# Two cross-attention layers with feed-forward layers, the last with gated LoRA

A Trainium2 kernel in Tile, and a series of changes to it. Each change is traced through the code, then its result is given.

The kernel takes four batches of 256 rows through a latent cross-attention with 16 heads, a feed-forward layer with dequantised weights, a grouped-query cross-attention over context and own keys, and a feed-forward layer with gated LoRA. Each call of `slot` finishes the exponentials and the product of head `cur` while the scores of head `nxt` are issued, and `fill` runs queued work: every entry whose `last` slot has come, and other eligible entries while the budget `us` is positive. TensorE does matmuls and transposes into PSUM, ScalarE evacuates and takes exponentials, VectorE does maxima, subtractions, norms and the residual adds that read PSUM, GpSimd does the other adds into the residual tiles `xs`, and all DMAs are issued on `nc.sync`. Inside `manual_schedule` the listed engines keep the written order, while Tile generates the waits from tile accesses and hands out the `bufs` slots of each tag. After the four batches the gate weights are formed over all of them, and a last loop adds the LoRA term and the bias `b1` to the rows parked in the DRAM tile `held`.

## The inputs

The reference program's inputs, by name, type and shape:

~~~text
x: float32 [4, 256, 512]
ctx_4096: float32 [4, 1601, 512]
L0_xattn_Wq_d: float32 [512, 64]
L0_xattn_W_qk: float32 [64, 512]
L0_xattn_Wkv_d: float32 [512, 32]
L0_xattn_Wv_u: float32 [32, 512]
L0_ffn_weight_q: int32 [512, 512]
L0_ffn_scale: float32 [512, 4]
L0_ffn_zero_point: float32 [512, 4]
L0_ffn_bias: float32 [512]
L1_xattn_Wq: float32 [1536, 512]
L1_xattn_Wk: float32 [384, 512]
L1_xattn_Wv: float32 [384, 512]
L1_xattn_Wo: float32 [512, 1536]
L1_ffn_W: float32 [512, 512]
L1_ffn_b: float32 [512]
L1_ffn_A: float32 [512, 32]
L1_ffn_Bmat: float32 [32, 512]
L1_ffn_LiMEs: float32 [8, 32]
~~~

## The kernel

This version passes the check below.

~~~python
import math
from contextlib import ExitStack
import concourse.bass as bass
import concourse.tile as tile
from concourse import bass_isa, mybir
from concourse._compat import with_exitstack
from concourse.masks import make_identity
F32 = mybir.dt.float32
I32 = mybir.dt.int32
AF = mybir.ActivationFunctionType
ALU = mybir.AluOpType
AX = mybir.AxisListType
P = 128
B, T, D = 4, 256, 512
S = 1601
NQ = T // P
NC = D // P
NT = B * NQ
LN_EPS = 1e-5
H0, L0 = 16, 32
LQ = 64
H1, KV, HD = 16, 4, 96
G = H1 // KV
S1 = T + S
R, E = 32, 8
LORA_SCALE = 16.0 / R
GATE_EPS = 1e-6
def splits(n, size):
    return [(a, min(size, n - a)) for a in range(0, n, size)]
@with_exitstack
def xattn_ffn_x2_kernel(
    ctx: ExitStack,
    tc: tile.TileContext,
    x: bass.AP,
    ctxT: bass.AP,
    wq_d: bass.AP,
    w_qk: bass.AP,
    wkv_d: bass.AP,
    wv_u: bass.AP,
    w0qT: bass.AP,
    scaleT: bass.AP,
    zeroT: bass.AP,
    b0: bass.AP,
    wqT: bass.AP,
    wkT: bass.AP,
    wvT: bass.AP,
    woT: bass.AP,
    w1T: bass.AP,
    b1: bass.AP,
    a_lo: bass.AP,
    b_lo: bass.AP,
    limes: bass.AP,
    limesT: bass.AP,
    out: bass.AP,
):
    nc = tc.nc
    const = ctx.enter_context(tc.tile_pool(name="const", bufs=1))
    big = ctx.enter_context(tc.tile_pool(name="big", bufs=1))
    work = ctx.enter_context(tc.tile_pool(name="work", bufs=2))
    small = ctx.enter_context(tc.tile_pool(name="small", bufs=4))
    psum = ctx.enter_context(
        tc.tile_pool(name="psum", bufs=1, space=bass.MemoryType.PSUM)
    )
    def ptile(name):
        return work.tile([P, 512], F32, tag="p", bufs=2, name=name)
    def s_psum(name):
        return psum.tile([P, 4, T], F32, tag="s", bufs=2, name=name)
    def o_psum(name):
        return psum.tile([P, T], F32, tag="o", bufs=1, name=name)
    def m_psum(name):
        return psum.tile([P, 2, T], F32, tag="m", bufs=1, name=name)
    def aux_psum(name):
        return psum.tile([P, 512], F32, tag="aux", bufs=2, name=name)
    ident = const.tile([P, P], F32, name="ident")
    make_identity(nc, ident)
    neg_half = const.tile([P, NQ], F32, name="neg_half")
    nc.gpsimd.memset(neg_half, -0.5)
    xs = {}
    held = tc.dram_tile([NT * P, D], F32, name="held")
    def load_x(b):
        for q in range(NQ):
            t = b * NQ + q
            xs[t] = work.tile([P, D], F32, tag="x", bufs=2 * NQ, name=f"x_{t}")
            nc.sync.dma_start(out=xs[t], in_=x[t * P : (t + 1) * P, :])
    def load_ctx(b):
        t = big.tile([P, NC, S], F32, tag="ctxT", name=f"ctxT_{b}")
        for c in range(NC):
            nc.sync.dma_start(out=t[:, c, :], in_=ctxT[b, c * P : (c + 1) * P, :])
        return t
    load_x(0)
    wq_d_sb = const.tile([P, NC, 2, LQ], F32, name="wq_d_sb")
    for r in range(2):
        nc.sync.dma_start(
            out=wq_d_sb[:, :, r, :], in_=wq_d.rearrange("(c p) n -> p c n", p=P)
        )
    w_qk_sb = const.tile([P, H0 // 2, 4, L0], F32, name="w_qk_sb")
    for r in range(4):
        for k in range(2):
            nc.sync.dma_start(
                out=w_qk_sb[k * LQ : (k + 1) * LQ, :, r, :],
                in_=w_qk.rearrange("q (k h l) -> k q h l", k=2, l=L0)[k],
            )
    wkv_d_sb = const.tile([P, NC, L0], F32, name="wkv_d_sb")
    nc.sync.dma_start(out=wkv_d_sb, in_=wkv_d.rearrange("(c p) n -> p c n", p=P))
    first_ctx = load_ctx(0)
    wv_h = const.tile([P, H0, 33], F32, name="wv_h")
    nc.gpsimd.memset(wv_h, 0.0)
    for r in (0, 64):
        nc.sync.dma_start(
            out=wv_h[r : r + L0, :, 0:32], in_=wv_u.rearrange("l (h d) -> l h d", d=32)
        )
        nc.gpsimd.memset(wv_h[r + 32 : r + 33, :, 32:33], 1.0)
    b_rows = const.tile([R + 1, D], F32, name="b_rows")
    b0_sb = const.tile([P, D], F32, name="b0_sb")
    nc.sync.dma_start(out=b0_sb, in_=b0.to_broadcast([P, D]))
    w0_held = tc.dram_tile([P, NC * D], F32, name="w0_held")
    w0T = work.tile([P, NC, D], F32, tag="wl", bufs=1, name="w0T")
    for c in range(NC):
        raw = work.tile([P, 512], I32, tag="S", bufs=8, name=f"w0_raw_{c}")
        nc.sync.dma_start(out=raw, in_=w0qT[c * P : (c + 1) * P, :])
        zb = ptile(f"w0_zero_{c}")
        nc.sync.dma_start(out=zb, in_=zeroT[c : c + 1, :].to_broadcast([P, D]))
        sb = ptile(f"w0_scale_{c}")
        nc.sync.dma_start(out=sb, in_=scaleT[c : c + 1, :].to_broadcast([P, D]))
        wf = w0T[:, c, :]
        nc.vector.tensor_copy(wf, raw)
        nc.gpsimd.tensor_tensor(wf, wf, zb, ALU.subtract)
        nc.gpsimd.tensor_tensor(wf, wf, sb, ALU.mult)
    nc.sync.dma_start(out=w0_held, in_=w0T.rearrange("p c n -> p (c n)"))
    def load_weight(src, name):
        n = src.shape[1]
        k = src.shape[0] // P
        t = const.tile([P, k, n], F32, name=name)
        for c in range(k):
            nc.sync.dma_start(out=t[:, c, :], in_=src[c * P : (c + 1) * P, :])
        return t
    wvT_sb = load_weight(wvT, "wvT_sb")
    wkT_sb = load_weight(wkT, "wkT_sb")
    a_sb = const.tile([P, NC, R], F32, name="a_sb")
    nc.sync.dma_start(out=a_sb, in_=a_lo.rearrange("(c p) r -> p c r", p=P))
    nc.sync.dma_start(out=b_rows[0:R, :], in_=b_lo)
    nc.sync.dma_start(out=b_rows[R : R + 1, :], in_=b1)
    limesT_sb = const.tile([R, E], F32, name="limesT_sb")
    nc.sync.dma_start(out=limesT_sb, in_=limesT)
    limes_bd = const.tile([B * E, B, R], F32, name="limes_bd")
    nc.gpsimd.memset(limes_bd, 0.0)
    for b in range(B):
        nc.sync.dma_start(out=limes_bd[b * E : (b + 1) * E, b, :], in_=limes)
    zT = const.tile([R + 1, B * T], F32, name="zT")
    nc.gpsimd.memset(zT[R : R + 1, :], 1.0)
    gate = const.tile([P, 2, B, E], F32, name="gate")
    def ln_normal(b, name):
        mv = small.tile([P, NQ, 2], F32, tag="mv", bufs=2, name=f"mv_{name}")
        for q in range(NQ):
            st = small.tile([P, 6], F32, tag="st", bufs=2, name=f"st_{name}_{q}")
            nc.vector.bn_stats(st, xs[b * NQ + q])
            nc.vector.bn_aggr(mv[:, q, :], st)
        rstd = small.tile([P, NQ], F32, tag="rstd", bufs=2, name=f"rstd_{name}")
        nc.vector.tensor_scalar(rstd, mv[:, :, 1], LN_EPS, None, ALU.add)
        nc.gpsimd.tensor_tensor(rstd, rstd, neg_half, ALU.pow)
        xns = []
        for q in range(NQ):
            xn = ptile(f"xn_{name}_{q}")
            nc.vector.tensor_scalar(
                xn,
                xs[b * NQ + q],
                mv[:, q, 0:1],
                rstd[:, q : q + 1],
                ALU.subtract,
                ALU.mult,
            )
            xns.append(xn)
        return xns
    def ln_transposed(name, xns):
        xnT = work.tile([P, NC, T], F32, tag="xnT", bufs=2, name=f"xnT_{name}")
        for q in range(NQ):
            tp = aux_psum(f"xn_tp_{name}_{q}")
            for c in range(NC):
                nc.tensor.transpose(
                    tp[:, c * P : (c + 1) * P], xns[q][:, c * P : (c + 1) * P], ident
                )
            dst = xnT[:, :, q * P : (q + 1) * P]
            src = tp.rearrange("p (c t) -> p c t", c=NC)
            if q == 0:
                nc.scalar.copy(dst, src)
            else:
                nc.vector.tensor_copy(dst, src)
        return xnT
    FULL = S // P
    DUP = (FULL + 1) * P - S
    ctx_at = [t * P for t in range(FULL)] + [S - P]
    NK0 = FULL + 1
    NK1 = NK0 + NQ
    VW = HD + 1
    key_at = ctx_at + [S + q * P for q in range(NQ)]
    ORDER0 = [[0, 4, 1, 5], [2, 6, 3, 7], [8, 12, 9], [10, 11]]
    GROUPS0 = [len(o) for o in ORDER0]
    GROUPS1 = [4, 4, 4, 3]
    st8 = [dict() for _ in range(B)]
    st8[0]["w0"] = w0T
    def load_w0(b):
        if b:
            w = work.tile([P, NC, D], F32, tag="wl", bufs=1, name=f"w0T_{b}")
            nc.sync.dma_start(out=w.rearrange("p c n -> p (c n)"), in_=w0_held)
            st8[b]["w0"] = w
    def load_w1(b):
        w = work.tile([P, NC, D], F32, tag="wl", bufs=1, name=f"w1T_{b}")
        nc.sync.dma_start(out=w, in_=w1T.rearrange("(c p) n -> p c n", p=P))
        st8[b]["w1"] = w
    def l0_latents(b):
        cT = st8[b]["cT"]
        ps = aux_psum(f"ckv_ps_{b}")
        for s in range(4):
            for c in range(NC):
                for r in range(4):
                    t = 4 * s + r
                    if t < NK0:
                        nc.tensor.matmul(
                            ps[r * L0 : (r + 1) * L0, s * P : (s + 1) * P],
                            lhsT=wkv_d_sb[:, c, :],
                            rhs=cT[:, c, ctx_at[t] : ctx_at[t] + P],
                            start=(c == 0),
                            stop=(c == NC - 1),
                        )
        ckvT = work.tile([P, 4, P], F32, tag="ckvT", bufs=1, name=f"ckvT_{b}")
        flat = ckvT.rearrange("p s k -> p (s k)")
        nc.gpsimd.memset(ckvT[:, 3, :], 0.0)
        nc.scalar.copy(flat[:, : 3 * P], ps[:, : 3 * P])
        nc.scalar.copy(flat[0:L0, 3 * P :], ps[0:L0, 3 * P :])
        st8[b]["ckvT"] = ckvT
    def l0_latents_T(b):
        ckvT = st8[b]["ckvT"]
        ps = aux_psum(f"ckv_tp_{b}")
        for s in range(4):
            nc.tensor.transpose(ps[:, s * P : (s + 1) * P], ckvT[:, s, :], ident)
        ckv = work.tile([P, 16, 2, L0], F32, tag="ckv", bufs=1, name=f"ckv_{b}")
        nc.gpsimd.memset(ckv[:, :, 1, :], 1.0)
        nc.scalar.copy(ckv[:, :, 0, :], ps.rearrange("p (t l) -> p t l", l=L0))
        nc.gpsimd.memset(ckv[0:DUP, FULL, :, :], 0.0)
        st8[b]["ckv"] = ckv
    def l0_query_latent(b):
        xnT = ln_transposed(f"a0_{b}", st8[b]["xn"])
        ps = aux_psum(f"cq_ps_{b}")
        for c in range(NC):
            nc.tensor.matmul(
                ps[:, :T],
                lhsT=wq_d_sb[:, c, :, :].rearrange("p r n -> p (r n)"),
                rhs=xnT[:, c, :],
                start=(c == 0),
                stop=(c == NC - 1),
            )
        cqT = work.tile([P, T], F32, tag="cqT", bufs=1, name=f"cqT_{b}")
        nc.scalar.copy(cqT, ps[:, :T])
        st8[b]["cqT"] = cqT
    def l0_query(b, hg, i):
        if i == 0:
            st8[b]["q0", hg] = work.tile(
                [P, 4, T], F32, tag="q", bufs=2, name=f"q0_{b}_{hg}"
            )
        qr = st8[b]["q0", hg]
        ps = aux_psum(f"q0_ps_{b}_{hg}_{i}")
        for j in range(2):
            h = hg * 4 + i * 2 + j
            rows = slice(h // 8 * LQ, (h // 8 + 1) * LQ)
            nc.tensor.matmul(
                ps[:, j * T : (j + 1) * T],
                lhsT=w_qk_sb[rows, h % 8, :, :].rearrange("q r l -> q (r l)"),
                rhs=st8[b]["cqT"][rows, :],
                start=True,
                stop=True,
            )
        nc.scalar.copy(qr[:, 2 * i : 2 * i + 2, :].rearrange("p j t -> p (j t)"), ps)
    def l0_output(b, hg, q):
        ps = aux_psum(f"vu_ps_{b}_{hg}_{q}")
        for j in range(4):
            nc.tensor.matmul(
                ps[:, j * 33 : (j + 1) * 33],
                lhsT=st8[b]["oT0", hg * 4 + j][:, q * P : (q + 1) * P],
                rhs=wv_h[:, hg * 4 + j, :],
                start=True,
                stop=True,
            )
        ov = ps[:, : 4 * 33].rearrange("p (h d) -> p h d", h=4)
        den = small.tile([P, 4], F32, tag="den", bufs=2, name=f"den_{b}_{hg}_{q}")
        nc.vector.reciprocal(den, ov[:, :, 32])
        o = small.tile([P, 4, 32], F32, tag="o0", bufs=2, name=f"o0n_{b}_{hg}_{q}")
        nc.vector.tensor_tensor(
            o, ov[:, :, 0:32], den[:, :, None].to_broadcast([P, 4, 32]), ALU.mult
        )
        xt = xs[b * NQ + q][:, hg * P : (hg + 1) * P]
        nc.gpsimd.tensor_tensor(xt, xt, o.rearrange("p h d -> p (h d)"), ALU.add)
    def l0_bias(b):
        for q in range(NQ):
            xt = xs[b * NQ + q]
            nc.gpsimd.tensor_tensor(xt, xt, b0_sb, ALU.add)
    def linear(b, q, xnT, w, name):
        ps = aux_psum(f"{name}_{b}_{q}")
        for c in range(NC):
            nc.tensor.matmul(
                ps,
                lhsT=xnT[:, c, q * P : (q + 1) * P],
                rhs=w[:, c, :],
                start=(c == 0),
                stop=(c == NC - 1),
            )
        xt = xs[b * NQ + q]
        nc.vector.tensor_tensor(xt, xt, ps, ALU.add)
    def new_values(b):
        v = work.tile([P, NK1, KV, VW], F32, tag="v", bufs=1, name=f"v_{b}")
        nc.gpsimd.memset(v[:, :, :, HD:VW], 1.0)
        st8[b]["v"] = v
    def values(b, t, src, a):
        v = st8[b]["v"]
        ps = aux_psum(f"v_ps_{b}_{t}")
        for c in range(NC):
            nc.tensor.matmul(
                ps[:, : KV * HD],
                lhsT=src[:, c, a : a + P],
                rhs=wvT_sb[:, c, :],
                start=(c == 0),
                stop=(c == NC - 1),
            )
        nc.scalar.copy(
            v[:, t, :, 0:HD], ps[:, : KV * HD].rearrange("p (k d) -> p k d", k=KV)
        )
        if t == FULL:
            nc.gpsimd.memset(v[0:DUP, t, :, :], 0.0)
    def ctx_values(b, t):
        values(b, t, st8[b]["cT"], ctx_at[t])
    def keys(b, kv, src, a, w, at):
        if at == 0:
            st8[b]["kT", kv] = work.tile(
                [HD, S1], F32, tag="kT", bufs=2, name=f"kT_{b}_{kv}"
            )
        ps = aux_psum(f"k_ps_{b}_{kv}_{at}")
        for c in range(NC):
            nc.tensor.matmul(
                ps[:HD, :w],
                lhsT=wkT_sb[:, c, kv * HD : (kv + 1) * HD],
                rhs=src[:, c, a : a + w],
                start=(c == 0),
                stop=(c == NC - 1),
            )
        nc.scalar.copy(st8[b]["kT", kv][:, at : at + w], ps[:HD, :w])
    def ctx_keys(b, kv, a, w):
        keys(b, kv, st8[b]["cT"], a, w, a)
    def load_wq(b, kv):
        wq = work.tile([P, NC, G * HD], F32, tag="wq", bufs=1, name=f"wq_{b}_{kv}")
        nc.sync.dma_start(
            out=wq,
            in_=wqT.rearrange("(c p) n -> p c n", p=P)[
                :, :, kv * G * HD : (kv + 1) * G * HD
            ],
        )
        st8[b]["wq"] = wq
    def load_wo(b, kv):
        wo = work.tile([HD, G, D], F32, tag="wo", bufs=1, name=f"wo_{b}_{kv}")
        nc.sync.dma_start(
            out=wo,
            in_=woT[kv * G * HD : (kv + 1) * G * HD, :].rearrange(
                "(g d) n -> d g n", d=HD
            ),
        )
        st8[b]["wo"] = wo
    def l1_query(b, kv, i):
        if i == 0:
            st8[b]["q1", kv] = work.tile(
                [HD, G, T], F32, tag="q", bufs=2, name=f"q1_{b}_{kv}"
            )
        qT = st8[b]["q1", kv]
        ps = aux_psum(f"q1_ps_{b}_{kv}_{i}")
        for j in range(2):
            g = 2 * i + j
            for c in range(NC):
                nc.tensor.matmul(
                    ps[:HD, j * T : (j + 1) * T],
                    lhsT=st8[b]["wq"][:, c, g * HD : (g + 1) * HD],
                    rhs=st8[b]["xnT1"][:, c, :],
                    start=(c == 0),
                    stop=(c == NC - 1),
                )
        nc.scalar.copy(
            qT[:, 2 * i : 2 * i + 2, :].rearrange("p j t -> p (j t)"), ps[:HD, :]
        )
        if i == 1 and kv + 1 < KV:
            load_wq(b, kv + 1)
    def l1_normalise(b, kv):
        oT, sums = st8[b]["oT1", kv], st8[b]["sums", kv]
        nc.vector.reciprocal(sums, sums)
        for g in range(G):
            rb = small.tile([HD, T], F32, tag="rb", bufs=1, name=f"rb_{b}_{kv}_{g}")
            nc.gpsimd.partition_broadcast(rb, sums[32 * g : 32 * g + 1, :], HD)
            nc.gpsimd.tensor_tensor(oT[:, g, :], oT[:, g, :], rb, ALU.mult)
    def l1_output(b, kv, q):
        ps = aux_psum(f"wo_ps_{b}_{kv}_{q}")
        for g in range(G):
            nc.tensor.matmul(
                ps,
                lhsT=st8[b]["oT1", kv][:, g, q * P : (q + 1) * P],
                rhs=st8[b]["wo"][:, g, :],
                start=(g == 0),
                stop=(g == G - 1),
            )
        xt = xs[b * NQ + q]
        nc.vector.tensor_tensor(xt, xt, ps, ALU.add)
        if q == 1 and kv + 1 < KV:
            load_wo(b, kv + 1)
    def l1_gate(b):
        xnT = st8[b]["xnTf"]
        ps = aux_psum(f"z_ps_{b}")
        for c in range(NC):
            nc.tensor.matmul(
                ps[:R, :T],
                lhsT=a_sb[:, c, :],
                rhs=xnT[:, c, :],
                start=(c == 0),
                stop=(c == NC - 1),
            )
        nc.scalar.copy(zT[:R, b * T : (b + 1) * T], ps[:R, :T])
        ps = aux_psum(f"g_ps_{b}")
        for c in range(NC):
            nc.tensor.matmul(
                ps[:, :E],
                lhsT=xnT[:, c, 1:T:2],
                rhs=st8[b]["w1"][:, c, :E],
                start=(c == 0),
                stop=False,
            )
        nc.tensor.matmul(
            ps[:, :E],
            lhsT=zT[R : R + 1, 0:P],
            rhs=b_rows[R : R + 1, :E],
            start=False,
            stop=True,
        )
        nc.vector.tensor_copy(gate[:, 0, b, :], ps[:, :E])
    def l1_gate_delta(b):
        ps = aux_psum(f"d_ps_{b}")
        nc.tensor.matmul(
            ps[:, :E],
            lhsT=zT[:R, b * T + 1 : (b + 1) * T : 2],
            rhs=limesT_sb,
            start=True,
            stop=True,
        )
        nc.vector.tensor_copy(gate[:, 1, b, :], ps[:, :E])
    def hold(b):
        for t in range(b * NQ, (b + 1) * NQ):
            nc.sync.dma_start(out=held[t * P : (t + 1) * P, :], in_=xs[t])
    class Head:
        def copy(self, g, ps):
            n = self.groups[g]
            t = work.tile([P, 4, T], F32, tag="S", bufs=8, name=f"S{self.name}_{g}")
            nc.scalar.copy(t[:, :n, :], ps)
            self.tiles.append(t)
        def maxima(self, g):
            n, t = self.groups[g], self.tiles[g]
            if g == 0:
                self.mx = work.tile([P, 2, T], F32, tag="mx", bufs=2, name=f"mx{self.name}")
                nc.vector.tensor_tensor(self.mx, t[:, 0:2, :], t[:, 2:4, :], ALU.max)
                return
            for a, w in splits(n, 2):
                nc.vector.tensor_tensor(
                    self.mx[:, :w, :], self.mx[:, :w, :], t[:, a : a + w, :], ALU.max
                )
        def last_maximum(self):
            mx = self.mx
            nc.vector.tensor_tensor(mx[:, 0, :], mx[:, 0, :], mx[:, 1, :], ALU.max)
        def max_over_keys(self):
            self.mp = m_psum(f"m_ps{self.name}")
            for q in range(NQ):
                nc.tensor.transpose(
                    self.mp[:, 0, q * P : (q + 1) * P],
                    self.mx[:, 0, q * P : (q + 1) * P],
                    ident,
                )
            self.m = small.tile([P, NQ], F32, tag="m", bufs=2, name=f"m{self.name}")
            nc.vector.tensor_reduce(
                self.m,
                self.mp[:, 0, :].rearrange("p (q k) -> p q k", q=NQ),
                AX.X,
                ALU.max,
            )
        def spread_max(self):
            for q in range(NQ):
                nc.tensor.transpose(
                    self.mp[:, 1, q * P : (q + 1) * P],
                    self.m[:, q : q + 1].to_broadcast([P, P]),
                    ident,
                )
            self.mb = work.tile([P, T], F32, tag="mB", bufs=2, name=f"mB{self.name}")
            nc.vector.tensor_copy(self.mb, self.mp[:, 1, :])
        def subtract(self, g):
            n, t = self.groups[g], self.tiles[g]
            nc.vector.tensor_tensor(
                t[:, :n, :],
                t[:, :n, :],
                self.mb[:, None, :].to_broadcast([P, n, T]),
                ALU.subtract,
            )
        def weights(self, g):
            n, t = self.groups[g], self.tiles[g]
            nc.scalar.activation(t[:, :n, :], t[:, :n, :], AF.Exp, scale=self.scale)
    class Head0(Head):
        layer, groups, scale = 0, GROUPS0, 1.0 / math.sqrt(L0)
        steps = [[0, 1], [2, 3]]
        def __init__(self, b, h):
            self.b, self.h, self.name, self.tiles = b, h, f"0_{b}_{h}", []
        def scores(self, step):
            pss = [s_psum(f"s{self.name}_{g}") for g in self.steps[step]]
            qr = st8[self.b]["q0", self.h // 4]
            for s in (2 * step, 2 * step + 1):
                for r in range(4):
                    if 4 * s + r < NK0:
                        rows = slice(r * L0, (r + 1) * L0)
                        nc.tensor.matmul(
                            pss[r // 2][:, 2 * (r % 2) + s % 2, :],
                            lhsT=st8[self.b]["ckvT"][rows, s, :],
                            rhs=qr[rows, self.h % 4, :],
                            start=True,
                            stop=True,
                        )
            for g, ps in zip(self.steps[step], pss):
                self.copy(g, ps[:, 0:4:2, :] if g == 3 else ps[:, : self.groups[g], :])
        def product(self):
            po = o_psum(f"o{self.name}")
            run = [(t, g, i) for g, o in enumerate(ORDER0) for i, t in enumerate(o)]
            halves = [[r for r in run if r[0] % 2 == par] for par in range(2)]
            for k in range(len(halves[0])):
                for par in range(2):
                    if k < len(halves[par]):
                        t, g, i = halves[par][k]
                        nc.tensor.matmul(
                            po[64 * par : 64 * par + 64, :],
                            lhsT=st8[self.b]["ckv"][:, t, :, :].rearrange("p o l -> p (o l)"),
                            rhs=self.tiles[g][:, i, :],
                            start=(k == 0),
                            stop=(k == len(halves[par]) - 1),
                        )
            oT = work.tile([P, T], F32, tag="oT0", bufs=4, name=f"oT0{self.name}")
            nc.scalar.copy(oT, po)
            st8[self.b]["oT0", self.h] = oT
    class Head1(Head):
        layer, groups, scale = 1, GROUPS1, 1.0 / math.sqrt(HD)
        steps = [[0], [1], [2], [3]]
        def __init__(self, b, h):
            self.b, self.h, self.name, self.tiles = b, h, f"1_{b}_{h}", []
            self.kv, self.g = h // G, h % G
        def scores(self, step):
            ps = s_psum(f"s{self.name}_{step}")
            for i in range(self.groups[step]):
                a = key_at[4 * step + i]
                nc.tensor.matmul(
                    ps[:, i, :],
                    lhsT=st8[self.b]["kT", self.kv][:, a : a + P],
                    rhs=st8[self.b]["q1", self.kv][:, self.g, :],
                    start=True,
                    stop=True,
                )
            self.copy(step, ps[:, : self.groups[step], :])
        def product(self):
            b, kv, g = self.b, self.kv, self.g
            if g == 0:
                st8[b]["oT1", kv] = work.tile(
                    [HD, G, T], F32, tag="oT1", bufs=2, name=f"oT1_{b}_{kv}"
                )
                sums = work.tile([P, T], F32, tag="sums", bufs=2, name=f"sums_{b}_{kv}")
                nc.gpsimd.memset(sums, 1.0)
                st8[b]["sums", kv] = sums
            po = o_psum(f"o{self.name}")
            for t in range(NK1):
                nc.tensor.matmul(
                    po[:VW, :],
                    lhsT=st8[b]["v"][:, t, kv, :],
                    rhs=self.tiles[t // 4][:, t % 4, :],
                    start=(t == 0),
                    stop=(t == NK1 - 1),
                )
            nc.scalar.copy(st8[b]["oT1", kv][:, g, :], po[:HD, :])
            nc.scalar.copy(st8[b]["sums", kv][32 * g : 32 * g + 1, :], po[HD:VW, :])
    queue = []
    now = [0]
    def later(us, first, last, what, *args):
        queue.append((us, first, last, what, args))
    def fill(us):
        k = 0
        while k < len(queue):
            cost, first, last, what, args = queue[k]
            if last <= now[0] or (us > 0 and first <= now[0]):
                us -= cost
                queue.pop(k)
                what(*args)
            else:
                k += 1
    def slot(cur, nxt, before, after):
        ready = []
        def more(n):
            while nxt is not None and len(ready) < n and nxt.steps_done < len(nxt.steps):
                nxt.scores(nxt.steps_done)
                ready.extend(nxt.steps[nxt.steps_done])
                nxt.steps_done += 1
        more(2)
        cur.maxima(3)
        cur.last_maximum()
        cur.max_over_keys()
        if nxt is not None:
            nxt.maxima(0)
        if cur.layer == 1:
            more(3)
        cur.spread_max()
        cur.subtract(0)
        cur.weights(0)
        if nxt is None or nxt.layer == 1:
            more(4)
            fill(before)
        else:
            fill(before)
            more(4)
        cur.subtract(1)
        cur.weights(1)
        if nxt is not None:
            nxt.maxima(1)
        cur.subtract(2)
        cur.weights(2)
        cur.subtract(3)
        cur.weights(3)
        if nxt is not None:
            nxt.maxima(2)
        cur.product()
        fill(after)
        now[0] += 1
    Head.steps_done = 0
    def first_scores(head):
        while head.steps_done < len(head.steps):
            head.scores(head.steps_done)
            head.steps_done += 1
        for g in range(3):
            head.maxima(g)
    def load(b):
        if b:
            load_x(b)
        st8[b]["cT"] = load_ctx(b) if b else first_ctx
    def l0_norm(b):
        st8[b]["xn"] = ln_normal(b, f"a0_{b}")
    def f1_norm(b):
        st8[b]["xnf"] = ln_normal(b, f"f1_{b}")
    def f1_norm_T(b):
        st8[b]["xnTf"] = ln_transposed(f"f1_{b}", st8[b]["xnf"])
    def f1_linear(b, q):
        linear(b, q, st8[b]["xnTf"], st8[b]["w1"], "f1")
        if q == NQ - 1:
            hold(b)
    def queue_start(b, s):
        later(0.1, s - 4, s - 4, l0_norm, b)
        later(2.0, s - 3, s - 3, l0_latents, b)
        later(0.5, s - 3, s - 3, l0_latents_T, b)
        later(2.5, s - 3, s - 3, l0_query_latent, b)
        for i in range(2):
            later(0.9, s - 2, s - 2, l0_query, b, 0, i)
    for_k = splits(S, 512)
    engines = {getattr(mybir.EngineType, e) for e in ("PE", "Activation", "DVE", "Pool")}
    with tc.manual_schedule(engines=engines):
        load(0)
        queue_start(0, 0)
        fill(0)
        first_scores_of = Head0(0, 0)
        first_scores(first_scores_of)
        heads = [Head0(0, h) for h in range(H0)]
        heads[0] = first_scores_of
        for b in range(B):
            s0 = now[0]
            new_values(b)
            load_wq(b, 0)
            load_wo(b, 0)
            later(0.0, s0 + 8, s0 + 8, load_w0, b)
            for hg in range(1, 4):
                for i in range(2):
                    later(0.9, s0 + 4 * hg - 3 + i, s0 + 4 * hg - 2, l0_query, b, hg, i)
            for hg in range(4):
                for q in range(NQ):
                    s = s0 + 4 * hg + 4
                    later(0.9, s, s if hg < 3 else 10**9, l0_output, b, hg, q)
            for a, w in for_k:
                later(4 * w / 600, s0, s0 + H0, ctx_keys, b, 0, a, w)
            for t in range(NK0):
                later(2.6, s0, s0 + 10**6, ctx_values, b, t)
            for a, w in for_k:
                later(4 * w / 600, s0, s0 + 10**6, ctx_keys, b, 1, a, w)
            for h in range(H0):
                slot(heads[h], heads[h + 1] if h + 1 < H0 else None, 2.2, 0)
            for q in range(NQ):
                l0_output(b, 3, q)
            queue[:] = [e for e in queue if e[3] is not l0_output]
            fill(5)
            xns = ln_normal(b, f"f0_{b}")
            l0_bias(b)
            fill(6)
            xnT = ln_transposed(f"f0_{b}", xns)
            fill(2)
            for q in range(NQ):
                linear(b, q, xnT, st8[b]["w0"], "f0")
            load_w1(b)
            fill(2)
            xns = ln_normal(b, f"a1_{b}")
            fill(9)
            st8[b]["xnT1"] = xnT1 = ln_transposed(f"a1_{b}", xns)
            fill(2)
            for i in range(2):
                l1_query(b, 0, i)
            keys(b, 0, xnT1, 0, T, S)
            heads = [Head1(b, h) for h in range(H1)]
            for q in range(NQ):
                values(b, NK0 + q, xnT1, q * P)
            for e in [e for e in queue if e[3] in (ctx_values, ctx_keys)]:
                queue.remove(e)
                e[3](*e[4])
            first_scores(heads[0])
            s0 = now[0]
            for kv in range(1, KV):
                s = s0 + 4 * kv
                later(1.8, s - 4, s - 2, keys, b, kv, xnT1, 0, T, S) if kv == 1 else None
                for i in range(2):
                    later(3.5, s - 4, s - 2, l1_query, b, kv, i)
                if kv + 1 < KV:
                    for a, w in for_k:
                        later(4 * w / 600, s, s + 2, ctx_keys, b, kv + 1, a, w)
                    later(1.8, s, s + 2, keys, b, kv + 1, xnT1, 0, T, S)
            for kv in range(KV):
                s = s0 + 4 * kv + 4
                later(0.1, s, s, l1_normalise, b, kv)
                for q in range(NQ):
                    later(3.5, s + 1, s + 2, l1_output, b, kv, q)
            s = s0 + H1
            if b + 1 < B:
                later(0.0, s - 6, s - 6, load, b + 1)
                queue_start(b + 1, s)
            later(0.1, s + 2, s + 3, f1_norm, b)
            later(1.0, s + 3, s + 4, f1_norm_T, b)
            later(2.5, s + 4, s + 5, l1_gate, b)
            later(0.3, s + 5, s + 6, l1_gate_delta, b)
            for q in range(NQ):
                later(3.5, s + 5, s + 6, f1_linear, b, q)
            following = [Head0(b + 1, h) for h in range(H0)] if b + 1 < B else []
            line = heads + following
            for h in range(H1):
                slot(line[h], line[h + 1] if h + 1 < len(line) else None, 4.5, 0)
            heads = following
        while queue:
            fill(10)
            now[0] += 1
    peak = small.tile([P, 2], F32, tag="peak", bufs=1, name="peak")
    nc.vector.tensor_reduce(peak, gate, AX.XY, ALU.max, apply_absolute_value=True)
    top = small.tile([P, 2], F32, tag="top", bufs=1, name="top")
    nc.gpsimd.partition_all_reduce(top, peak, P, bass_isa.ReduceOp.max)
    inv = small.tile([P, 2], F32, tag="inv", bufs=1, name="inv")
    nc.vector.tensor_scalar(inv, top, GATE_EPS, None, ALU.max)
    nc.vector.reciprocal(inv, inv)
    nc.vector.tensor_scalar(inv, inv, 0.5, None, ALU.mult)
    def gtile(name):
        return small.tile([P, B, E], F32, tag=name, bufs=1, name=name)
    def gcol(name):
        return small.tile([P, B], F32, tag=name, bufs=1, name=name)
    def wide(col):
        return col[:, :, None].to_broadcast([P, B, E])
    logits = gtile("logits")
    nc.vector.tensor_scalar(logits, gate[:, 0], inv[:, 0:1], None, ALU.mult)
    nc.vector.scalar_tensor_tensor(
        logits, gate[:, 1], inv[:, 1:2], logits, ALU.mult, ALU.add
    )
    lmax = gcol("lmax")
    nc.vector.tensor_reduce(lmax, logits, AX.X, ALU.max)
    nc.vector.tensor_tensor(logits, logits, wide(lmax), ALU.subtract)
    probs = gtile("probs")
    nc.scalar.activation(probs, logits, AF.Exp)
    psums = gcol("psums")
    nc.vector.tensor_reduce(psums, probs, AX.X, ALU.add)
    nc.vector.reciprocal(psums, psums)
    nc.vector.tensor_tensor(probs, probs, wide(psums), ALU.mult)
    ranked = gtile("ranked")
    for b in range(B):
        nc.vector.max(ranked[:, b, :], probs[:, b, :])
    sig = gtile("sig")
    nc.vector.tensor_tensor(
        sig, probs, ranked[:, :, 1:2].to_broadcast([P, B, E]), ALU.subtract
    )
    nc.scalar.activation(sig, sig, AF.Exp, scale=-2.0)
    nc.vector.tensor_scalar(sig, sig, 1.0, None, ALU.add)
    nc.vector.reciprocal(sig, sig)
    nc.vector.tensor_tensor(probs, probs, sig, ALU.mult)
    wsums = gcol("wsums")
    nc.vector.tensor_reduce(wsums, probs, AX.X, ALU.add)
    nc.vector.tensor_scalar(wsums, wsums, 1e-9, None, ALU.add)
    nc.vector.reciprocal(wsums, wsums)
    wts = ptile("wts")
    nc.gpsimd.memset(wts[:, :P], 0.0)
    nc.vector.tensor_tensor(
        wts[:, : B * E].rearrange("p (b e) -> p b e", b=B),
        probs,
        wide(wsums),
        ALU.mult,
    )
    ps = aux_psum("wts_tp")
    nc.tensor.transpose(ps[:, :P], wts[:, :P], ident)
    wtsT = ptile("wtsT")
    nc.vector.tensor_copy(wtsT[: B * E, :P], ps[: B * E, :P])
    mix = aux_psum("mix")
    for b in range(B):
        nc.tensor.matmul(
            mix[:R, b * P : (b + 1) * P],
            lhsT=limes_bd[:, b, :],
            rhs=wtsT[: B * E, :P],
            start=True,
            stop=True,
        )
    pairs = zT[:R, :].rearrange("r (a s) -> r a s", s=2)
    nc.vector.scalar_tensor_tensor(
        pairs,
        pairs,
        LORA_SCALE,
        mix[:R, :, None].to_broadcast([R, B * P, 2]),
        ALU.mult,
        ALU.mult,
    )
    for t in range(NT):
        ps = aux_psum(f"out_ps_{t}")
        nc.tensor.matmul(
            ps,
            lhsT=zT[:, t * P : (t + 1) * P],
            rhs=b_rows[: R + 1, :],
            start=True,
            stop=True,
        )
        y = work.tile([P, D], F32, tag="x", bufs=2 * NQ, name=f"y_{t}")
        nc.sync.dma_start(out=y, in_=held[t * P : (t + 1) * P, :])
        nc.vector.tensor_tensor(y, y, ps, ALU.add)
        nc.sync.dma_start(out=out[t * P : (t + 1) * P, :], in_=y)
def kernel(**inputs):
    import numpy as np
    import concourse.bacc as bacc
    from concourse.bass_utils import run_bass_kernel_spmd
    a = {k: np.asarray(v) for k, v in inputs.items()}
    ins = [
        ("x", a["x"].reshape(B * T, D)),
        ("ctxT", a["ctx_4096"].transpose(0, 2, 1)),
        ("wq_d", a["L0_xattn_Wq_d"]),
        ("w_qk", a["L0_xattn_W_qk"]),
        ("wkv_d", a["L0_xattn_Wkv_d"]),
        ("wv_u", a["L0_xattn_Wv_u"]),
        ("w0qT", a["L0_ffn_weight_q"].T),
        ("scaleT", a["L0_ffn_scale"].T),
        ("zeroT", a["L0_ffn_zero_point"].T),
        ("b0", a["L0_ffn_bias"].reshape(1, D)),
        ("wqT", a["L1_xattn_Wq"].T),
        ("wkT", a["L1_xattn_Wk"].T),
        ("wvT", a["L1_xattn_Wv"].T),
        ("woT", a["L1_xattn_Wo"].T),
        ("w1T", a["L1_ffn_W"].T),
        ("b1", a["L1_ffn_b"].reshape(1, D)),
        ("a_lo", a["L1_ffn_A"]),
        ("b_lo", a["L1_ffn_Bmat"]),
        ("limes", a["L1_ffn_LiMEs"]),
        ("limesT", a["L1_ffn_LiMEs"].T),
    ]
    nc = bacc.Bacc("TRN2", target_bir_lowering=False, num_devices=1)
    arrays, args = {}, []
    for name, v in ins:
        v = np.ascontiguousarray(v)
        arrays[f"in_{name}"] = v
        dt = mybir.dt.from_np(v.dtype)
        args.append(nc.dram_tensor(f"in_{name}", v.shape, dt, kind="ExternalInput").ap())
    args.append(nc.dram_tensor("out_0", (B * T, D), F32, kind="ExternalOutput").ap())
    with tile.TileContext(nc) as tc:
        xattn_ffn_x2_kernel(tc, *args)
    r = run_bass_kernel_spmd(nc, [arrays], core_ids=[0])
    return r.results[0]["out_0"].reshape(B, T, D)
~~~

## The check

Each version is built for the chip and then run in the instruction-level simulator with its race detector on. The run must end, and the outputs must be finite and agree with the reference within bounds. A version can fail by a data race (a PSUM bank conflict among them), a semaphore race, a deadlock, NaN or inf, wrong values, a read of memory that it has not written, or a refusal by the build. The simulator fills memory that was never written with NaN and refuses most reads of bytes that still belong to an earlier tile. Tile gives a tile its slot at its first write; tiles of one tag take their slots in the order in which the code first writes them, while other ready work may be reordered; a deadlock over slots is found when the kernel is built.

## Change 1, to the kernel above

~~~diff
--- before.py
+++ after.py
@@ -196,6 +196,7 @@
     ORDER0 = [[0, 4, 1, 5], [2, 6, 3, 7], [8, 12, 9], [10, 11]]
     GROUPS0 = [len(o) for o in ORDER0]
     GROUPS1 = [4, 4, 4, 3]
+    rsums = tc.dram_tile([B * KV, G * T], F32, name="rsums")
     st8 = [dict() for _ in range(B)]
     st8[0]["w0"] = w0T
     def load_w0(b):
@@ -592,42 +593,34 @@
                 what(*args)
             else:
                 k += 1
-    def slot(cur, nxt, before, after):
+    def slot(cur, nxt, between, before):
         ready = []
         def more(n):
             while nxt is not None and len(ready) < n and nxt.steps_done < len(nxt.steps):
                 nxt.scores(nxt.steps_done)
                 ready.extend(nxt.steps[nxt.steps_done])
                 nxt.steps_done += 1
+        l0 = nxt is not None and nxt.layer == 0
         more(2)
         cur.maxima(3)
         cur.last_maximum()
         cur.max_over_keys()
         if nxt is not None:
             nxt.maxima(0)
-        if cur.layer == 1:
+        if not l0:
             more(3)
         cur.spread_max()
-        cur.subtract(0)
-        cur.weights(0)
-        if nxt is None or nxt.layer == 1:
-            more(4)
-            fill(before)
-        else:
-            fill(before)
-            more(4)
-        cur.subtract(1)
-        cur.weights(1)
-        if nxt is not None:
-            nxt.maxima(1)
-        cur.subtract(2)
-        cur.weights(2)
-        cur.subtract(3)
-        cur.weights(3)
-        if nxt is not None:
-            nxt.maxima(2)
+        if l0:
+            fill(between)
+        more(4)
+        for g in range(4):
+            cur.subtract(g)
+            cur.weights(g)
+        fill(before)
+        for g in (1, 2):
+            if nxt is not None:
+                nxt.maxima(g)
         cur.product()
-        fill(after)
         now[0] += 1
     Head.steps_done = 0
     def first_scores(head):
@@ -687,7 +680,7 @@
             for a, w in for_k:
                 later(4 * w / 600, s0, s0 + 10**6, ctx_keys, b, 1, a, w)
             for h in range(H0):
-                slot(heads[h], heads[h + 1] if h + 1 < H0 else None, 2.2, 0)
+                slot(heads[h], heads[h + 1] if h + 1 < H0 else None, 0.9, 2.2)
             for q in range(NQ):
                 l0_output(b, 3, q)
             queue[:] = [e for e in queue if e[3] is not l0_output]
@@ -743,7 +736,7 @@
             following = [Head0(b + 1, h) for h in range(H0)] if b + 1 < B else []
             line = heads + following
             for h in range(H1):
-                slot(line[h], line[h + 1] if h + 1 < len(line) else None, 4.5, 0)
+                slot(line[h], line[h + 1] if h + 1 < len(line) else None, 0.9, 4.5)
             heads = following
         while queue:
             fill(10)
~~~

The change reorders `slot`: `more(4)` now precedes every `subtract` and `weights`, queued work runs in `fill(between)` and `fill(before)`, `maxima(1)` and `maxima(2)` of `nxt` follow it, and an unused `rsums` is declared. Two things are to be checked: whether each due `l0_output` runs before `cur.product` needs its `oT0` slot, and whether the scores `more` issues find their `q0`, `S` and `s` tiles ready.

For `hg < 3`, `l0_output(b, hg, q)` has first and last slot `s0 + 4 * hg + 4`, and `fill` runs an entry with `last <= now[0]` whatever its budget. Heads 0 to 3 hold the four `oT0` slots, and head 4 writes a fifth tile in slot `s0 + 4`. There `nxt` is head 5, so `l0` is true and `fill(between)` runs both readers of group 0 before `cur.product()`. Slots 8 and 12 carry the deadlines of groups 1 and 2. Group 3 is read by the explicit `l0_output(b, 3, q)` after the loop. Each slot is released before it is needed.

Head `4 * hg` is scored in slot `4 * hg - 1`, and its `l0_query` calls are due in slot `4 * hg - 2`. The next batch's head 0 is scored in layer-1 slot 15, with its queries due in slot 14. Of the eight `S` buffers four belong to `cur`; the other four were last read by the preceding `product`, or, in the very first slot, by the copies of the `w0_raw` tiles. `scores` copies its `s` tiles out in the same call, and `more(4)` makes all four groups before `maxima(1)` and `maxima(2)` read them.

Verdict: it passes the check.

Result: the version passed the check.

## Change 2, on top of change 1

~~~diff
--- before.py
+++ after.py
@@ -388,10 +388,15 @@
     def l1_normalise(b, kv):
         oT, sums = st8[b]["oT1", kv], st8[b]["sums", kv]
         nc.vector.reciprocal(sums, sums)
-        for g in range(G):
-            rb = small.tile([HD, T], F32, tag="rb", bufs=1, name=f"rb_{b}_{kv}_{g}")
-            nc.gpsimd.partition_broadcast(rb, sums[32 * g : 32 * g + 1, :], HD)
-            nc.gpsimd.tensor_tensor(oT[:, g, :], oT[:, g, :], rb, ALU.mult)
+        row = rsums[b * KV + kv : b * KV + kv + 1, :]
+        nc.sync.dma_start(
+            out=row.rearrange("o (g t) -> (o g) t", g=G), in_=sums[0:P:32, :]
+        )
+        rb = work.tile([HD, G, T], F32, tag="rb", bufs=1, name=f"rb_{b}_{kv}")
+        nc.sync.dma_start(
+            out=rb.rearrange("p g t -> p (g t)"), in_=row.to_broadcast([HD, G * T])
+        )
+        nc.gpsimd.tensor_tensor(oT, oT, rb, ALU.mult)
     def l1_output(b, kv, q):
         ps = aux_psum(f"wo_ps_{b}_{kv}_{q}")
         for g in range(G):
@@ -664,7 +669,7 @@
             s0 = now[0]
             new_values(b)
             load_wq(b, 0)
-            load_wo(b, 0)
+            later(0.0, s0 + 6, s0 + 6, load_wo, b, 0)
             later(0.0, s0 + 8, s0 + 8, load_w0, b)
             for hg in range(1, 4):
                 for i in range(2):
~~~

The change makes `l1_normalise` write four rows of `sums` to `rsums` and read them back broadcast into one larger `rb`, and it queues `load_wo(b, 0)` for slot `s0 + 6`. Two things are to be checked: whether `sums[0:P:32, :]`, `rsums` and `rb` give each head its own reciprocals after the write lands, and whether the larger `rb` fits in SBUF.

`product` copies head `g`'s sums into row `32 * g` of `sums`, and `reciprocal` covers the whole tile. `sums[0:P:32, :]` names rows 0, 32, 64 and 96, four rows of 256, which land in order in the 1,024 values of `row`. The partition step is in the leading dimension, where the Trainium skill's page "DMA: Bandwidth & Descriptors" says the DGE takes it. The second DMA reads the same DRAM row, so Tile makes it wait for the write; `rb[:, g, :]` then holds head `g`'s reciprocals on all 96 partitions. Each of the 16 pairs of `b` and `kv` has its own row.

The new `rb` takes 4,096 bytes in `work`, raising 149,824 to 153,920, and `small` falls from 3,072 to 2,048. With `const` at 31,104 and `big` at 25,632 the total is 212,704 of about 212,992 bytes, so it fits.

`load_wo(b, 0)` in slot `s0 + 6` follows `l1_output(b - 1, 3, q)`, due in `s0 + 2`, and precedes layer 1.

Verdict: it passes the check.

Result: the version passed the check.

## Change 3, to the kernel above

~~~diff
--- before.py
+++ after.py
@@ -73,6 +73,8 @@
         return psum.tile([P, 512], F32, tag="aux", bufs=2, name=name)
     ident = const.tile([P, P], F32, name="ident")
     make_identity(nc, ident)
+    ones = const.tile([P, P], F32, name="ones")
+    nc.gpsimd.memset(ones, 1.0)
     neg_half = const.tile([P, NQ], F32, name="neg_half")
     nc.gpsimd.memset(neg_half, -0.5)
     xs = {}
@@ -113,8 +115,7 @@
     b_rows = const.tile([R + 1, D], F32, name="b_rows")
     b0_sb = const.tile([P, D], F32, name="b0_sb")
     nc.sync.dma_start(out=b0_sb, in_=b0.to_broadcast([P, D]))
-    w0_held = tc.dram_tile([P, NC * D], F32, name="w0_held")
-    w0T = work.tile([P, NC, D], F32, tag="wl", bufs=1, name="w0T")
+    w0T = const.tile([P, NC, D], F32, name="w0T")
     for c in range(NC):
         raw = work.tile([P, 512], I32, tag="S", bufs=8, name=f"w0_raw_{c}")
         nc.sync.dma_start(out=raw, in_=w0qT[c * P : (c + 1) * P, :])
@@ -126,7 +127,6 @@
         nc.vector.tensor_copy(wf, raw)
         nc.gpsimd.tensor_tensor(wf, wf, zb, ALU.subtract)
         nc.gpsimd.tensor_tensor(wf, wf, sb, ALU.mult)
-    nc.sync.dma_start(out=w0_held, in_=w0T.rearrange("p c n -> p (c n)"))
     def load_weight(src, name):
         n = src.shape[1]
         k = src.shape[0] // P
@@ -136,6 +136,7 @@
         return t
     wvT_sb = load_weight(wvT, "wvT_sb")
     wkT_sb = load_weight(wkT, "wkT_sb")
+    w1T_sb = load_weight(w1T, "w1T_sb")
     a_sb = const.tile([P, NC, R], F32, name="a_sb")
     nc.sync.dma_start(out=a_sb, in_=a_lo.rearrange("(c p) r -> p c r", p=P))
     nc.sync.dma_start(out=b_rows[0:R, :], in_=b_lo)
@@ -197,16 +198,6 @@
     GROUPS0 = [len(o) for o in ORDER0]
     GROUPS1 = [4, 4, 4, 3]
     st8 = [dict() for _ in range(B)]
-    st8[0]["w0"] = w0T
-    def load_w0(b):
-        if b:
-            w = work.tile([P, NC, D], F32, tag="wl", bufs=1, name=f"w0T_{b}")
-            nc.sync.dma_start(out=w.rearrange("p c n -> p (c n)"), in_=w0_held)
-            st8[b]["w0"] = w
-    def load_w1(b):
-        w = work.tile([P, NC, D], F32, tag="wl", bufs=1, name=f"w1T_{b}")
-        nc.sync.dma_start(out=w, in_=w1T.rearrange("(c p) n -> p c n", p=P))
-        st8[b]["w1"] = w
     def l0_latents(b):
         cT = st8[b]["cT"]
         ps = aux_psum(f"ckv_ps_{b}")
@@ -388,7 +379,7 @@
         oT, sums = st8[b]["oT1", kv], st8[b]["sums", kv]
         nc.vector.reciprocal(sums, sums)
         for g in range(G):
-            rb = small.tile([HD, T], F32, tag="rb", bufs=1, name=f"rb_{b}_{kv}_{g}")
+            rb = small.tile([HD, T], F32, tag="rb", bufs=2, name=f"rb_{b}_{kv}_{g}")
             nc.gpsimd.partition_broadcast(rb, sums[32 * g : 32 * g + 1, :], HD)
             nc.gpsimd.tensor_tensor(oT[:, g, :], oT[:, g, :], rb, ALU.mult)
     def l1_output(b, kv, q):
@@ -422,13 +413,13 @@
             nc.tensor.matmul(
                 ps[:, :E],
                 lhsT=xnT[:, c, 1:T:2],
-                rhs=st8[b]["w1"][:, c, :E],
+                rhs=w1T_sb[:, c, :E],
                 start=(c == 0),
                 stop=False,
             )
         nc.tensor.matmul(
             ps[:, :E],
-            lhsT=zT[R : R + 1, 0:P],
+            lhsT=ones[R : R + 1, :],
             rhs=b_rows[R : R + 1, :E],
             start=False,
             stop=True,
@@ -562,9 +553,9 @@
             b, kv, g = self.b, self.kv, self.g
             if g == 0:
                 st8[b]["oT1", kv] = work.tile(
-                    [HD, G, T], F32, tag="oT1", bufs=2, name=f"oT1_{b}_{kv}"
+                    [HD, G, T], F32, tag="oT1", bufs=1, name=f"oT1_{b}_{kv}"
                 )
-                sums = work.tile([P, T], F32, tag="sums", bufs=2, name=f"sums_{b}_{kv}")
+                sums = work.tile([P, T], F32, tag="sums", bufs=1, name=f"sums_{b}_{kv}")
                 nc.gpsimd.memset(sums, 1.0)
                 st8[b]["sums", kv] = sums
             po = o_psum(f"o{self.name}")
@@ -647,7 +638,7 @@
     def f1_norm_T(b):
         st8[b]["xnTf"] = ln_transposed(f"f1_{b}", st8[b]["xnf"])
     def f1_linear(b, q):
-        linear(b, q, st8[b]["xnTf"], st8[b]["w1"], "f1")
+        linear(b, q, st8[b]["xnTf"], w1T_sb, "f1")
         if q == NQ - 1:
             hold(b)
     def queue_start(b, s):
@@ -672,14 +663,13 @@
             new_values(b)
             load_wq(b, 0)
             load_wo(b, 0)
-            later(0.0, s0 + 8, s0 + 8, load_w0, b)
             for hg in range(1, 4):
                 for i in range(2):
                     later(0.9, s0 + 4 * hg - 3 + i, s0 + 4 * hg - 2, l0_query, b, hg, i)
             for hg in range(4):
                 for q in range(NQ):
                     s = s0 + 4 * hg + 4
-                    later(0.9, s, s if hg < 3 else 10**9, l0_output, b, hg, q)
+                    later(0.9, s, s + q if hg < 3 else 10**9, l0_output, b, hg, q)
             for a, w in for_k:
                 later(4 * w / 600, s0, s0 + H0, ctx_keys, b, 0, a, w)
             for t in range(NK0):
@@ -691,15 +681,14 @@
             for q in range(NQ):
                 l0_output(b, 3, q)
             queue[:] = [e for e in queue if e[3] is not l0_output]
+            l0_bias(b)
             fill(5)
             xns = ln_normal(b, f"f0_{b}")
-            l0_bias(b)
             fill(6)
             xnT = ln_transposed(f"f0_{b}", xns)
             fill(2)
             for q in range(NQ):
-                linear(b, q, xnT, st8[b]["w0"], "f0")
-            load_w1(b)
+                linear(b, q, xnT, w0T, "f0")
             fill(2)
             xns = ln_normal(b, f"a1_{b}")
             fill(9)
~~~

The change keeps `w0T` and `w1T_sb` as constants, adds `ones`, gives `oT1` and `sums` one buffer and `rb` two, relaxes an `l0_output` deadline, and moves `l0_bias` before `ln_normal`. Two things are to be checked: whether all pools together fit in an SBUF partition, and whether the readers of each `oT1` and `oT0` tile can run before `product` needs its slot.

`const` held 31,104 bytes per partition; `ones` adds 512, and `w0T` and `w1T_sb` add 8,192 each, making 48,000. `big` has one `ctxT` tile of 25,632. `work` had 149,824; it loses `wl` (8,192), one `oT1` buffer (4,096) and one `sums` buffer (1,024), leaving 136,512. The three pools use 210,144 of 212,992 bytes (224 KiB less 16 KiB of DMA scratch), so at most 2,848 remain. `small` had 3,072 bytes, and the second `rb` buffer makes it 4,096. It does not fit, and the build stops at that pool.

Further faults lie behind this. `product` of head `4 * kv + 4` writes a new `oT1` in slot `4 * kv + 4`, while `l1_output(b, kv, q)`, which reads the only buffer, has first slot `4 * kv + 5`. The second `l0_output` of a group may likewise fall one slot behind the `product` that needs its `oT0` slot. `l0_bias` now also changes `xs` before `ln_normal` reads it. Pools are placed as the kernel function closes, before scheduling or execution, so the space is met first.

Verdict: the build refuses it.

Result: the version was refused by the build.

~~~text
ValueError: Not enough space for pool "small" with 4 kb per partition, max_allocated=0 in MemoryType.SB. There was 2.625 kb per partition left
  Pool allocated at kernel.py:60
  line 862, in kernel: xattn_ffn_x2_kernel(tc, *args)
~~~

## Change 4, on top of change 1

~~~diff
--- before.py
+++ after.py
@@ -651,7 +651,7 @@
         for i in range(2):
             later(0.9, s - 2, s - 2, l0_query, b, 0, i)
     for_k = splits(S, 512)
-    engines = {getattr(mybir.EngineType, e) for e in ("PE", "Activation", "DVE", "Pool")}
+    engines = {getattr(mybir.EngineType, e) for e in ("PE", "Activation", "DVE", "Pool", "SP")}
     with tc.manual_schedule(engines=engines):
         load(0)
         queue_start(0, 0)
@@ -664,7 +664,7 @@
             s0 = now[0]
             new_values(b)
             load_wq(b, 0)
-            load_wo(b, 0)
+            later(0.0, s0 + 6, s0 + 6, load_wo, b, 0)
             later(0.0, s0 + 8, s0 + 8, load_w0, b)
             for hg in range(1, 4):
                 for i in range(2):
@@ -736,7 +736,7 @@
             following = [Head0(b + 1, h) for h in range(H0)] if b + 1 < B else []
             line = heads + following
             for h in range(H1):
-                slot(line[h], line[h + 1] if h + 1 < len(line) else None, 0.9, 4.5)
+                slot(line[h], line[h + 1] if h + 1 < len(line) else None, 4.5, 0)
             heads = following
         while queue:
             fill(10)
~~~

The change adds `SP` to the manually scheduled engines, queues `load_wo(b, 0)` for slot `s0 + 6`, and passes 4.5 and 0 as `between` and `before` in the second layer's slots. Two things are to be checked: whether no DMA in `SP` order waits on work that needs a later `SP` DMA, and whether deadlines alone run `l1_query`, `keys` and `ctx_keys` before the scores that read them.

`SP` now issues in written order. `load_wq(b, 0)` reuses a slot last read by `l1_query(b - 1, 3, 1)`, due in layer-1 slot 10. `load_wo(b, 0)` in slot `s0 + 6` follows `l1_output(b - 1, 3, q)`, due in `s0 + 2`. `load_w0` in `s0 + 8` follows `f1_linear`, due in `s0 + 6`. `load(b + 1)` in layer-1 slot 10 stands behind the last `ctx_keys` in the queue, and its `x` slots were read by `hold(b - 1)`. `load_w1` and the later `wq` and `wo` loads are written after the matmuls that free their slots. No DMA waits on a later one.

With a layer-1 `nxt`, `l0` is false, so `fill(between)` is skipped and `fill(0)` runs only entries with `last <= now[0]`. The `l1_query` and `keys` entries of group `kv` have `last` at layer-1 slot `4 * kv - 2`: 2, 6 and 10, and the `ctx_keys` entries of groups 2 and 3 have it at 6 and 10. Head `4 * kv` is scored in slot `4 * kv - 1`: 3, 7 and 11. Group 0 and the leftover context entries are issued before `first_scores`. Every operand is written one slot ahead.

Verdict: it passes the check.

Result: the version passed the check.

## Change 5, to the kernel above

~~~diff
--- before.py
+++ after.py
@@ -687,7 +687,7 @@
             for a, w in for_k:
                 later(4 * w / 600, s0, s0 + 10**6, ctx_keys, b, 1, a, w)
             for h in range(H0):
-                slot(heads[h], heads[h + 1] if h + 1 < H0 else None, 2.2, 0)
+                slot(heads[h], heads[h + 1] if h + 1 < H0 else None, 0.9, 2.2)
             for q in range(NQ):
                 l0_output(b, 3, q)
             queue[:] = [e for e in queue if e[3] is not l0_output]
~~~

The change gives the first layer's slots a budget of 0.9 for the `fill` before `cur.product` and 2.2 for the one after it. Two things are to be checked: whether each `l0_output` with a due deadline still runs before `cur.product` needs its `oT0` slot, and whether every `l0_query` has written its `q0` tile before `nxt.scores` reads it.

`fill` runs an entry with `last <= now[0]` before it looks at the budget. The `l0_output` entries of groups 0, 1 and 2 have `last` at `s0 + 4`, `s0 + 8` and `s0 + 12`, the slots in which heads 4, 8 and 12 ask for a fifth, ninth and thirteenth `oT0` tile. `fill(before)` stands ahead of `cur.product()`, so both readers of the old group run first. In slot `s0 + 4` of batches 1 to 3, `l1_gate` costs 2.5 and exhausts the 0.9, yet the due entries still run. Group 3 is read by the explicit calls after the loop.

`l0_query(b, hg, i)` has `last` at `s0 + 4 * hg - 2`: 2, 6 and 10. Head `4 * hg` is scored in slots 3, 7 and 11, so `q0` is written one slot ahead. Work moved behind `product` by the 2.2 takes no slot early: `l0_query` for group `hg` starts no sooner than slot `4 * hg - 3`, and the last reader of the `q` tile it replaces was scored earlier, in slot 2 for `hg` 2 and slot 6 for `hg` 3.

Verdict: it passes the check.

Result: the version passed the check.

## Change 6, on top of change 2

~~~diff
--- before.py
+++ after.py
@@ -656,7 +656,7 @@
         for i in range(2):
             later(0.9, s - 2, s - 2, l0_query, b, 0, i)
     for_k = splits(S, 512)
-    engines = {getattr(mybir.EngineType, e) for e in ("PE", "Activation", "DVE", "Pool")}
+    engines = {getattr(mybir.EngineType, e) for e in ("PE", "Activation", "DVE", "Pool", "SP")}
     with tc.manual_schedule(engines=engines):
         load(0)
         queue_start(0, 0)
@@ -685,7 +685,7 @@
             for a, w in for_k:
                 later(4 * w / 600, s0, s0 + 10**6, ctx_keys, b, 1, a, w)
             for h in range(H0):
-                slot(heads[h], heads[h + 1] if h + 1 < H0 else None, 0.9, 2.2)
+                slot(heads[h], heads[h + 1] if h + 1 < H0 else None, 2.2, 0)
             for q in range(NQ):
                 l0_output(b, 3, q)
             queue[:] = [e for e in queue if e[3] is not l0_output]
~~~

The change adds `SP` to the manually scheduled engines and passes 2.2 and 0 as `between` and `before` in the first layer's slots. Two things are to be checked: whether every DMA in `SP` order, those of `l1_normalise` and `load_wo` included, waits only on work that needs no later `SP` DMA, and whether each `l0_output` still runs before `cur.product` needs its `oT0` slot.

`SP` keeps the written order here. `l1_normalise(b - 1, 3)` runs in slot `s0`: its `rsums` write needs the reciprocal before it, and its `rb` read needs that write and the one `rb` slot, last read by the Pool multiply four slots earlier. `l1_output(b - 1, 3, q)` is due in `s0 + 2`, so `load_wo(b, 0)` in `s0 + 6` finds the single `wo` slot already read. `hold(b - 1)` follows `f1_linear`, due in `s0 + 6`, and `load_w0` in `s0 + 8` takes the `wl` slot after it. `load(b + 1)` in layer-1 slot 10 stands behind the last `ctx_keys`, and its `x` slots were read by `hold(b - 1)`. No DMA waits on one written later.

In slots 4, 8 and 12 `nxt` is a layer-0 head, so `fill(between)` runs ahead of `cur.product()`. Both `l0_output` entries of the old group have `last` in that slot and run whatever the budget, which frees its four `oT0` slots. `fill(0)` still runs due entries, and group 3 is read by the calls after the loop.

Verdict: it passes the check.

Result: the version passed the check.

## Change 7, to the kernel above

~~~diff
--- before.py
+++ after.py
@@ -679,7 +679,7 @@
             for hg in range(4):
                 for q in range(NQ):
                     s = s0 + 4 * hg + 4
-                    later(0.9, s, s if hg < 3 else 10**9, l0_output, b, hg, q)
+                    later(0.9, s, s + q if hg < 3 else 10**9, l0_output, b, hg, q)
             for a, w in for_k:
                 later(4 * w / 600, s0, s0 + H0, ctx_keys, b, 0, a, w)
             for t in range(NK0):
@@ -691,9 +691,9 @@
             for q in range(NQ):
                 l0_output(b, 3, q)
             queue[:] = [e for e in queue if e[3] is not l0_output]
+            l0_bias(b)
             fill(5)
             xns = ln_normal(b, f"f0_{b}")
-            l0_bias(b)
             fill(6)
             xnT = ln_transposed(f"f0_{b}", xns)
             fill(2)
~~~

The change lets the second `l0_output` of the first three head groups run one slot later and moves `l0_bias` ahead of `fill(5)` and `ln_normal`. Two things are to be checked: whether each `l0_output` can read its `oT0` tiles before in-order engines block on reusing their slots, and whether `ln_normal` for `f0` reads the `xs` values the reference normalises, relative to `b0_sb`.

`l0_output(b, hg, 1)` now has `last` at `s + 1`, so in slot `s` it runs only while `us` is positive. In batch 1, slot `s0 + 4`, `fill(2.2)` meets `l1_gate` first, at cost 2.5, leaving a negative budget. `l0_output(1, 0, 0)` is due and runs; `l0_output(1, 0, 1)` does not. `cur.product()` of head 4 then makes ACT wait in `nc.scalar.copy(oT, po)` for an `oT0` slot; heads 0 to 3 hold all four.

In slot `s0 + 5`, PE reaches `fill` and issues the `l1_gate_delta` matmul and `f1_linear(0, 0)`, taking both `aux` slots; the postponed `l0_output` needs a third. DVE must read those two out, but stands at `nxt.maxima(0)`, which needs head 6's `S` tile. ACT copies that tile only after the blocked `oT0` copy, whose slot needs the postponed `l0_output`. The circle is closed.

`l0_bias` also adds `b0_sb` to `xs` before `ln_normal` reads it, so the norm would take biased rows. Those values need execution; the deadlock is found earlier, in the build.

Verdict: it deadlocks.

Result: the version deadlocked.

~~~text
DeadlockException: Deadlock detected!
Tile x_4_5655 (needed by I-5656, InstDMACopy from kernel.py::84) is waiting for a slot of tag 'x' of pool 'work' (bufs=4); all of that tag's slots are held by x_0_80, x_1_82, x_2_2680, x_3_2682.
Tile w0T_1_3911 (needed by I-3912, InstDMACopy from kernel.py::204) is waiting for a slot of tag 'wl' of pool 'work' (bufs=1); all of that tag's slots are held by w1T_0_1626.
Tile ctxT_2_5659 (needed by I-5660, InstDMACopy from kernel.py::88) is waiting for a slot of tag 'ctxT' of pool 'big' (bufs=1); all of that tag's slots are held by ctxT_1_2684.
Tile wq_1_1_4651 (needed by I-4652, InstDMACopy from kernel.py::349) is waiting for a slot of tag 'wq' of pool 'work' (bufs=1); all of that tag's slots are held by wq_1_0_3211.
[cut]
~~~

## Change 8, to the kernel above

~~~diff
--- before.py
+++ after.py
@@ -658,7 +658,7 @@
         for i in range(2):
             later(0.9, s - 2, s - 2, l0_query, b, 0, i)
     for_k = splits(S, 512)
-    engines = {getattr(mybir.EngineType, e) for e in ("PE", "Activation", "DVE", "Pool")}
+    engines = {getattr(mybir.EngineType, e) for e in ("PE", "Activation", "DVE", "Pool", "SP")}
     with tc.manual_schedule(engines=engines):
         load(0)
         queue_start(0, 0)
~~~

The change adds `SP` to the manually scheduled engines, so DMAs issued there keep the order in which the code writes them. Two things are to be checked: whether `l1_output(b - 1, 3, q)` can release the `wo` slot without any `SP` DMA written after `load_wo(b, 0)`, and whether the `ctxT`, `x` and `wl` loads wait only on work that needs no later `SP` DMA.

`load_wo(b, 0)` is written before batch `b`'s slots, while the old tile's readers, `l1_output(b - 1, 3, q)`, run in slots `s0 + 1` and `s0 + 2`; on `SP` every later DMA stands behind this load. The readers need `oT1`, which `l1_normalise` scales in slot `s0` with `reciprocal` on DVE and `partition_broadcast` and a multiply on Pool, without a DMA. The heads scored meanwhile use `ckvT`, `ckv` and `q0`, made from `ctxT` and `x` loaded in layer-1 slot 10 of the preceding batch. The next DMAs, `hold(b - 1)` from slot `s0 + 5` and `load_w0` in `s0 + 8`, feed nothing in those slots. The `wo` slot is released and `SP` moves on.

`load(b + 1)` runs in layer-1 slot 10 behind the last `ctx_keys` in the queue, so all readers of `ctxT` are written earlier. Its `x` slots were read by `hold(b - 1)`, already issued. `load_w0` follows `f1_linear`, due in `s0 + 6`, and `load_w1` follows the `linear` calls that read `w0`. Each waits only on earlier work.

Verdict: it passes the check.

Result: the version passed the check.
